# Earlier field stages in the step order, and four table buffers instead of two for the one-hot lookups of the DLRM tower kernel

A Trainium2 kernel in raw Bass, reviewed for correctness before it was run.

## The reference

~~~python
import numpy as np
import jax
import jax.numpy as jnp
def _softmax(x, axis=-1):
    return jax.nn.softmax(x, axis=axis)
def _gelu(x):
    return jax.nn.gelu(x, approximate=True)
def _silu(x):
    return jax.nn.silu(x)
def _sigmoid(x):
    return jax.nn.sigmoid(x)
def _layernorm(x, axis=-1, eps=1e-05):
    m = jnp.mean(x, axis=axis, keepdims=True)
    v = jnp.var(x, axis=axis, keepdims=True)
    return (x - m) / jnp.sqrt(v + eps)
def _scatter_add(tgt, idx, src, axis=0):
    return tgt.at[idx].add(src)
def _segment_sum(src, seg, n):
    return jax.ops.segment_sum(src, seg, n)
kernel_name = 'mk_dlrm_tower_d1_rec_r8_09b791'
def setup_inputs(seed: int=0):
    np.random.seed(seed)
    _w = jnp.asarray
    def _rec_inputs():
        import jax
        import jax.numpy as jnp
        _tk = jax.random.key(seed)
        dense_ctx = jax.random.normal(jax.random.fold_in(_tk, 190), (512, 16), jnp.float32)
        ids = jnp.stack([jax.random.randint(jax.random.fold_in(_tk, 200 + f), (512,), 0, v, jnp.int32) for f, v in enumerate([1250, 1000, 125000, 1000, 1000, 12500, 1250, 1000, 12500, 1250, 1250, 1250, 12500, 1000, 12500, 125000, 12500, 125000, 1250, 1000, 1250, 1000, 1000, 1000, 1000, 12500, 1250, 1000, 1000, 12500, 1250, 12500])], axis=1)
        tbl_0 = 0.05 * jax.random.normal(jax.random.fold_in(_tk, 500 + 0), (1250, 64), jnp.float32)
        tbl_1 = 0.05 * jax.random.normal(jax.random.fold_in(_tk, 500 + 1), (1000, 64), jnp.float32)
        tbl_2 = 0.05 * jax.random.normal(jax.random.fold_in(_tk, 500 + 2), (125000, 64), jnp.float32)
        tbl_3 = 0.05 * jax.random.normal(jax.random.fold_in(_tk, 500 + 3), (1000, 64), jnp.float32)
        tbl_4 = 0.05 * jax.random.normal(jax.random.fold_in(_tk, 500 + 4), (1000, 64), jnp.float32)
        tbl_5 = 0.05 * jax.random.normal(jax.random.fold_in(_tk, 500 + 5), (12500, 64), jnp.float32)
        tbl_6 = 0.05 * jax.random.normal(jax.random.fold_in(_tk, 500 + 6), (1250, 64), jnp.float32)
        tbl_7 = 0.05 * jax.random.normal(jax.random.fold_in(_tk, 500 + 7), (1000, 64), jnp.float32)
        tbl_8 = 0.05 * jax.random.normal(jax.random.fold_in(_tk, 500 + 8), (12500, 64), jnp.float32)
        tbl_9 = 0.05 * jax.random.normal(jax.random.fold_in(_tk, 500 + 9), (1250, 64), jnp.float32)
        tbl_10 = 0.05 * jax.random.normal(jax.random.fold_in(_tk, 500 + 10), (1250, 64), jnp.float32)
        tbl_11 = 0.05 * jax.random.normal(jax.random.fold_in(_tk, 500 + 11), (1250, 64), jnp.float32)
        tbl_12 = 0.05 * jax.random.normal(jax.random.fold_in(_tk, 500 + 12), (12500, 64), jnp.float32)
        tbl_13 = 0.05 * jax.random.normal(jax.random.fold_in(_tk, 500 + 13), (1000, 64), jnp.float32)
        tbl_14 = 0.05 * jax.random.normal(jax.random.fold_in(_tk, 500 + 14), (12500, 64), jnp.float32)
        tbl_15 = 0.05 * jax.random.normal(jax.random.fold_in(_tk, 500 + 15), (125000, 64), jnp.float32)
        tbl_16 = 0.05 * jax.random.normal(jax.random.fold_in(_tk, 500 + 16), (12500, 64), jnp.float32)
        tbl_17 = 0.05 * jax.random.normal(jax.random.fold_in(_tk, 500 + 17), (125000, 64), jnp.float32)
        tbl_18 = 0.05 * jax.random.normal(jax.random.fold_in(_tk, 500 + 18), (1250, 64), jnp.float32)
        tbl_19 = 0.05 * jax.random.normal(jax.random.fold_in(_tk, 500 + 19), (1000, 64), jnp.float32)
        tbl_20 = 0.05 * jax.random.normal(jax.random.fold_in(_tk, 500 + 20), (1250, 64), jnp.float32)
        tbl_21 = 0.05 * jax.random.normal(jax.random.fold_in(_tk, 500 + 21), (1000, 64), jnp.float32)
        tbl_22 = 0.05 * jax.random.normal(jax.random.fold_in(_tk, 500 + 22), (1000, 64), jnp.float32)
        tbl_23 = 0.05 * jax.random.normal(jax.random.fold_in(_tk, 500 + 23), (1000, 64), jnp.float32)
        tbl_24 = 0.05 * jax.random.normal(jax.random.fold_in(_tk, 500 + 24), (1000, 64), jnp.float32)
        tbl_25 = 0.05 * jax.random.normal(jax.random.fold_in(_tk, 500 + 25), (12500, 64), jnp.float32)
        tbl_26 = 0.05 * jax.random.normal(jax.random.fold_in(_tk, 500 + 26), (1250, 64), jnp.float32)
        tbl_27 = 0.05 * jax.random.normal(jax.random.fold_in(_tk, 500 + 27), (1000, 64), jnp.float32)
        tbl_28 = 0.05 * jax.random.normal(jax.random.fold_in(_tk, 500 + 28), (1000, 64), jnp.float32)
        tbl_29 = 0.05 * jax.random.normal(jax.random.fold_in(_tk, 500 + 29), (12500, 64), jnp.float32)
        tbl_30 = 0.05 * jax.random.normal(jax.random.fold_in(_tk, 500 + 30), (1250, 64), jnp.float32)
        tbl_31 = 0.05 * jax.random.normal(jax.random.fold_in(_tk, 500 + 31), (12500, 64), jnp.float32)
        _rk = jax.random.fold_in(_tk, 7)
        W_top1 = 0.0441942 * jax.random.normal(jax.random.fold_in(_tk, 801), (512, 512), jnp.float32)
        W_top2 = 0.0441942 * jax.random.normal(jax.random.fold_in(_tk, 802), (512, 256), jnp.float32)
        W_top3 = 0.0625 * jax.random.normal(jax.random.fold_in(_tk, 803), (256, 1), jnp.float32)
        b_top1 = jnp.zeros((512,), jnp.float32)
        b_top2 = jnp.zeros((256,), jnp.float32)
        return (dense_ctx, ids, tbl_0, tbl_1, tbl_2, tbl_3, tbl_4, tbl_5, tbl_6, tbl_7, tbl_8, tbl_9, tbl_10, tbl_11, tbl_12, tbl_13, tbl_14, tbl_15, tbl_16, tbl_17, tbl_18, tbl_19, tbl_20, tbl_21, tbl_22, tbl_23, tbl_24, tbl_25, tbl_26, tbl_27, tbl_28, tbl_29, tbl_30, tbl_31, W_top1, b_top1, W_top2, b_top2, W_top3)
    dense_ctx, ids, tbl_0, tbl_1, tbl_2, tbl_3, tbl_4, tbl_5, tbl_6, tbl_7, tbl_8, tbl_9, tbl_10, tbl_11, tbl_12, tbl_13, tbl_14, tbl_15, tbl_16, tbl_17, tbl_18, tbl_19, tbl_20, tbl_21, tbl_22, tbl_23, tbl_24, tbl_25, tbl_26, tbl_27, tbl_28, tbl_29, tbl_30, tbl_31, W_top1, b_top1, W_top2, b_top2, W_top3 = _rec_inputs()
    def _L0_rec_setup():
        import jax, jax.numpy as jnp
        import numpy as np
        BATCH = 256
        NUM_FIELDS = 32
        EMBED = 64
        NPAIRS = NUM_FIELDS * (NUM_FIELDS - 1) // 2
        ROW, COL = np.triu_indices(NUM_FIELDS, k=1)
        ROW = jnp.asarray(ROW)
        COL = jnp.asarray(COL)
        key = jax.random.key(seed)
        k1, k2 = jax.random.split(key)
        emb_inputs = jax.random.normal(k1, (BATCH, NUM_FIELDS, EMBED), dtype=jnp.float32)
        fan_in = NPAIRS * EMBED
        fan_out = EMBED * EMBED
        std = float(np.sqrt(2.0 / (fan_in + fan_out)))
        kernel = jax.random.normal(k2, (EMBED, NPAIRS, EMBED), dtype=jnp.float32) * std
        return {'emb_inputs': emb_inputs, 'kernel': kernel}
    _L0_rec_all = _L0_rec_setup()
    _L0_rec_in = {k: v for k, v in _L0_rec_all.items() if k in ('kernel',)}
    del _L0_rec_all
    return {'dense_ctx': dense_ctx, 'ids': ids, 'tbl_0': tbl_0, 'tbl_1': tbl_1, 'tbl_2': tbl_2, 'tbl_3': tbl_3, 'tbl_4': tbl_4, 'tbl_5': tbl_5, 'tbl_6': tbl_6, 'tbl_7': tbl_7, 'tbl_8': tbl_8, 'tbl_9': tbl_9, 'tbl_10': tbl_10, 'tbl_11': tbl_11, 'tbl_12': tbl_12, 'tbl_13': tbl_13, 'tbl_14': tbl_14, 'tbl_15': tbl_15, 'tbl_16': tbl_16, 'tbl_17': tbl_17, 'tbl_18': tbl_18, 'tbl_19': tbl_19, 'tbl_20': tbl_20, 'tbl_21': tbl_21, 'tbl_22': tbl_22, 'tbl_23': tbl_23, 'tbl_24': tbl_24, 'tbl_25': tbl_25, 'tbl_26': tbl_26, 'tbl_27': tbl_27, 'tbl_28': tbl_28, 'tbl_29': tbl_29, 'tbl_30': tbl_30, 'tbl_31': tbl_31, 'W_top1': W_top1, 'b_top1': b_top1, 'W_top2': W_top2, 'b_top2': b_top2, 'W_top3': W_top3, 'L0_rec_kernel': _L0_rec_in['kernel']}
def reference(dense_ctx, ids, tbl_0, tbl_1, tbl_2, tbl_3, tbl_4, tbl_5, tbl_6, tbl_7, tbl_8, tbl_9, tbl_10, tbl_11, tbl_12, tbl_13, tbl_14, tbl_15, tbl_16, tbl_17, tbl_18, tbl_19, tbl_20, tbl_21, tbl_22, tbl_23, tbl_24, tbl_25, tbl_26, tbl_27, tbl_28, tbl_29, tbl_30, tbl_31, W_top1, b_top1, W_top2, b_top2, W_top3, L0_rec_kernel):
    import jax
    import jax.numpy as jnp
    def _L0_rec_ref(emb_inputs, kernel):
        import jax, jax.numpy as jnp
        import numpy as np
        BATCH = 256
        NUM_FIELDS = 32
        EMBED = 64
        NPAIRS = NUM_FIELDS * (NUM_FIELDS - 1) // 2
        ROW, COL = np.triu_indices(NUM_FIELDS, k=1)
        ROW = jnp.asarray(ROW)
        COL = jnp.asarray(COL)
        p = emb_inputs[:, ROW]
        q = emb_inputs[:, COL]
        kp = jnp.einsum('bpj,ipj->bpi', p, kernel)
        outputs = jnp.sum(kp * q, axis=-1)
        return outputs[:, None, :]
    e = jnp.stack([tbl_0[ids[:, 0]], tbl_1[ids[:, 1]], tbl_2[ids[:, 2]], tbl_3[ids[:, 3]], tbl_4[ids[:, 4]], tbl_5[ids[:, 5]], tbl_6[ids[:, 6]], tbl_7[ids[:, 7]], tbl_8[ids[:, 8]], tbl_9[ids[:, 9]], tbl_10[ids[:, 10]], tbl_11[ids[:, 11]], tbl_12[ids[:, 12]], tbl_13[ids[:, 13]], tbl_14[ids[:, 14]], tbl_15[ids[:, 15]], tbl_16[ids[:, 16]], tbl_17[ids[:, 17]], tbl_18[ids[:, 18]], tbl_19[ids[:, 19]], tbl_20[ids[:, 20]], tbl_21[ids[:, 21]], tbl_22[ids[:, 22]], tbl_23[ids[:, 23]], tbl_24[ids[:, 24]], tbl_25[ids[:, 25]], tbl_26[ids[:, 26]], tbl_27[ids[:, 27]], tbl_28[ids[:, 28]], tbl_29[ids[:, 29]], tbl_30[ids[:, 30]], tbl_31[ids[:, 31]]], axis=1)
    z = _L0_rec_ref(e, L0_rec_kernel)
    z = z.reshape(z.shape[0], -1)
    h = jnp.concatenate([z, dense_ctx], axis=1)
    h = jnp.maximum(h @ W_top1 + b_top1, 0.0)
    h = jnp.maximum(h @ W_top2 + b_top2, 0.0)
    y = h @ W_top3
    return y
_drawn_inputs = setup_inputs
def setup_inputs(seed=0):
    import zlib
    import numpy as np
    out = dict(_drawn_inputs(seed))
    spreads = {'b_top1': (0.0, 0.1), 'b_top2': (0.0, 0.1)}
    factors = {'tbl_0': 8.0,
     'tbl_1': 8.0,
     'tbl_2': 8.0,
     'tbl_3': 8.0,
     'tbl_4': 8.0,
     'tbl_5': 8.0,
     'tbl_6': 8.0,
     'tbl_7': 8.0,
     'tbl_8': 8.0,
     'tbl_9': 8.0,
     'tbl_10': 8.0,
     'tbl_11': 8.0,
     'tbl_12': 8.0,
     'tbl_13': 8.0,
     'tbl_14': 8.0,
     'tbl_15': 8.0,
     'tbl_16': 8.0,
     'tbl_17': 8.0,
     'tbl_18': 8.0,
     'tbl_19': 8.0,
     'tbl_20': 8.0,
     'tbl_21': 8.0,
     'tbl_22': 8.0,
     'tbl_23': 8.0,
     'tbl_24': 8.0,
     'tbl_25': 8.0,
     'tbl_26': 8.0,
     'tbl_27': 8.0,
     'tbl_28': 8.0,
     'tbl_29': 8.0,
     'tbl_30': 8.0,
     'tbl_31': 8.0,
     'L0_rec_kernel': 8.0}
    for name, (base, spread) in spreads.items():
        noise = np.random.default_rng([zlib.crc32(name.encode()), seed]).standard_normal(out[name].shape)
        drawn = base * np.exp(spread * noise) if base else spread * noise
        out[name] = jnp.asarray(drawn.astype(out[name].dtype))
    for name, factor in factors.items():
        out[name] = (out[name] * factor).astype(out[name].dtype)
    return out
~~~

## The kernel before

This version passed the check below.

~~~python
from contextlib import ExitStack
import concourse.bass as bass
from concourse import mybir
F32 = mybir.dt.float32
F32R = mybir.dt.float32r
I32 = mybir.dt.int32
ALU = mybir.AluOpType
ACT = mybir.ActivationFunctionType
P = 128
FIELDS = 32
D = 64
B = 512
BT = B // P
DENSE = 16
STAGES = FIELDS // 2
PAIRS = FIELDS * (FIELDS - 1) // 2
ONE_HOT_STAGES = (0, 2, 4)
SMALL_FIELDS = (1, 3, 4, 7, 13, 19)
SMALL_ROWS, SMALL_P = 1000, 125
SMALL_C = SMALL_ROWS // SMALL_P
H1, H2 = 512, 256
KC1, KC2, NC1, NC2 = 4, H1 // P, H1 // P, H2 // P
DIAG_PAIRS, CHUNK_PAIRS = STAGES, 32
CHUNKS = 1 + (PAIRS - DIAG_PAIRS) // CHUNK_PAIRS
BLOCKS_PER_CHUNK = CHUNK_PAIRS // 4
RAW_BUFS = 2
PARTS_BUFS = 2
SPLIT_BUFS = 6
GATHER_BUFS = 4
PSUM_BUFS = 3
PROD_BUFS = 5
LAG = 2
TILES_PER_CHUNK = 64
ONE_HOT_BUFS = 8
BATCH = 4
BATCHES = KC1 * TILES_PER_CHUNK // BATCH
def field_order():
    small, rest = iter(SMALL_FIELDS), iter(f for f in range(FIELDS) if f not in SMALL_FIELDS)
    return [next(small if place // 2 in ONE_HOT_STAGES else rest) for place in range(FIELDS)]
def pair_of(p, q):
    fields = field_order()
    r, c = sorted((fields[p], fields[q]))
    return r * (FIELDS - 1) - r * (r - 1) // 2 + c - r - 1, r == fields[q]
def pair_order():
    pairs = [pair_of(2 * l, 2 * l + 1) for l in range(STAGES)]
    for l in range(STAGES):
        for k in range(l):
            for c in (2 * l, 2 * l + 1):
                pairs += [pair_of(2 * k, c), pair_of(2 * k + 1, c)]
    return pairs
def chunk_pairs(n):
    return (0, DIAG_PAIRS) if n == 0 else (DIAG_PAIRS + (n - 1) * CHUNK_PAIRS, CHUNK_PAIRS)
def z_row(t, h):
    return P * (t // TILES_PER_CHUNK) + 32 * (t % 4) + 16 * h + (t % TILES_PER_CHUNK) // 4
def steps():
    order = [("fields", 0)]
    for l in range(STAGES):
        stage = [("block", l, k) for k in range(l)] + [("diagonal", l)]
        if l + 1 < STAGES:
            stage.insert(max(0, len(stage) - 9), ("fields", l + 1))
        order += stage
    return order
def tiles_of(step):
    return {"fields": 0, "block": 2, "diagonal": 1}[step[0]]
def z_layout():
    rows, spare, t = [0] * (PAIRS + DENSE), [], 0
    for step in steps():
        if step[0] == "block":
            _, l, k = step
            for c in (2 * l, 2 * l + 1):
                for h in (0, 1):
                    rows[z_row(t, h)] = pair_of(2 * k + h, c)[0]
                t += 1
        elif step[0] == "diagonal":
            l = step[1]
            rows[z_row(t, 0)] = pair_of(2 * l, 2 * l + 1)[0]
            rows[z_row(t, 1)] = PAIRS + l
            spare.append((l, z_row(t, 1)))
            t += 1
    return rows, spare
def split_schedule(order):
    before = {0: [0, 1]}
    n = 2
    for l in range(CHUNKS - 2):
        before.setdefault(order.index(("diagonal", l)) + 1, []).append(n)
        n += 1
    assert n == CHUNKS
    return before
def one_hot_schedule(order):
    before = {0: [(0, 0), (0, 1)]}
    for s, l in enumerate(ONE_HOT_STAGES[1:], 1):
        before.setdefault(order.index(("fields", l - 1)), []).append((s, 0))
        before.setdefault(order.index(("fields", l)) - 2, []).append((s, 1))
    return before
def build(nc, dense_t, ids, small_ids, row_numbers, tables, k_diag_pairs, k_pairs, w1, w2, b1_b2_w3, out):
    order = steps()
    split_before = split_schedule(order)
    one_hot_before = one_hot_schedule(order)
    gather_stages = [l for l in range(STAGES) if l not in ONE_HOT_STAGES]
    gather_no = {l: g for g, l in enumerate(gather_stages)}
    one_hot_no = {l: s for s, l in enumerate(ONE_HOT_STAGES)}
    fields_at = field_order()
    _, spare_rows = z_layout()
    products = [i for i, s in enumerate(order) if s[0] != "fields"]
    product_no = {i: n for n, i in enumerate(products)}
    step_of_tile = [i for i, s in enumerate(order) for _ in range(tiles_of(s))]
    last_tile = {i: t for t, i in enumerate(step_of_tile)}
    stage_products = [sum(1 for s in order if s[0] != "fields" and s[1] <= l) for l in range(STAGES)]
    blocks = [(l, k) for l in range(STAGES) for k in range(l)]
    block_product = {(s[1], s[2]): product_no[i] for i, s in enumerate(order) if s[0] == "block"}
    batches_after = {}
    for b in range(BATCHES):
        batches_after.setdefault(step_of_tile[BATCH * (b + 1) - 1] + LAG, []).append(b)
    per_chunk = TILES_PER_CHUNK // BATCH
    z_after = {i: bs[-1] // per_chunk for i, bs in batches_after.items() if (bs[-1] + 1) % per_chunk == 0}
    with ExitStack() as ctx:
        def sb(name, shape, dt=F32):
            return ctx.enter_context(nc.sbuf_tensor(name, shape, dt))
        def sem(name):
            return ctx.enter_context(nc.semaphore(name))
        half = CHUNK_PAIRS // 2 * D
        ids_sb = sb("ids_sb", [P, BT, FIELDS], I32)
        gathered = sb("gathered", [P, GATHER_BUFS, BT, 2, D])
        k_raw = sb("k_raw", [P, RAW_BUFS, half])
        k_parts = sb("k_parts", [P, PARTS_BUFS, 2, half], F32R)
        k_split = sb("k_split", [P, SPLIT_BUFS, 2 * half], F32R)
        k_diag = sb("k_diag", [P, DIAG_PAIRS * D + D], F32R)
        e_pair = sb("e_pair", [P, STAGES, B])
        e_parts = sb("e_parts", [P, 2, 2, B], F32R)
        e_moving = sb("e_moving", [P, 2, 2, 2, B], F32R)
        prod = sb("prod", [P, PROD_BUFS, 2 * B])
        select = sb("select", [P, 16, 32])
        ident = sb("ident", [P, P])
        one_hot = sb("one_hot", [P, ONE_HOT_BUFS, B], F32R)
        table_parts = k_split[:, SPLIT_BUFS - 1, :].rearrange("p (f n) -> p f n", f=2)
        row_no = sb("row_no", [P, SMALL_C])
        shared = sb("shared", [P, max(KC1 * B + KC1 * H1 + KC2 * H2, 2 * len(SMALL_FIELDS) * B)])
        z_sb = shared[:, 0:KC1 * B].rearrange("p (c b) -> p c b", c=KC1)
        w1_sb = shared[:, KC1 * B:KC1 * (B + H1)].rearrange("p (c n) -> p c n", c=KC1)
        w2_sb = shared[:, KC1 * (B + H1):KC1 * (B + H1) + KC2 * H2].rearrange("p (c n) -> p c n", c=KC2)
        small_raw = shared[:, 0:len(SMALL_FIELDS) * B].rearrange("p (f n) -> p f n", n=B)
        ids_all = shared[:, len(SMALL_FIELDS) * B:2 * len(SMALL_FIELDS) * B].bitcast(I32).rearrange(
            "p (f b) -> p f b", b=B)
        columns = sb("columns", [P, NC1 + 2 * NC2])
        b1_sb = columns[:, 0:NC1]
        b2_sb = columns[:, NC1:NC1 + NC2]
        w3_sb = columns[:, NC1 + NC2:]
        h1_sb = e_pair[:, 0:NC1, :]
        h2_sb = e_pair[:, NC1:NC1 + NC2, :]
        y_sb = e_pair[0:1, NC1 + NC2, :]
        slots = [ctx.enter_context(nc.psum_tensor(f"slot{i}", [P, 2 * B], F32)) for i in range(PSUM_BUFS)]
        z_ps = [ctx.enter_context(nc.psum_tensor(f"z_ps{i}", [P, B], F32)) for i in range(2)]
        ids_in = sem("ids_in")
        k_raw_in = [sem(f"k_raw_in{i}") for i in range(RAW_BUFS)]
        k_diag_in = sem("k_diag_in")
        k_split_in = [sem(f"k_split_in{i}") for i in range(SPLIT_BUFS)]
        row_no_in = sem("row_no_in")
        small_in = [sem(f"small_in{s}") for s in range(len(ONE_HOT_STAGES))]
        gather_in = [sem(f"gather_in{i}") for i in range(GATHER_BUFS)]
        weights_in = sem("weights_in")
        dense_in = [sem(f"dense_in{kc}") for kc in range(KC1)]
        y_out = sem("y_out")
        zeros_made = sem("zeros_made")
        consts_made = sem("consts_made")
        select_made = sem("select_made")
        k_hi_made = sem("k_hi_made")
        k_lo_made = sem("k_lo_made")
        table_hi_made = sem("table_hi_made")
        table_lo_made = sem("table_lo_made")
        one_hots_made = sem("one_hots_made")
        one_hots_used = sem("one_hots_used")
        fields_turned = sem("fields_turned")
        e_hi_made = sem("e_hi_made")
        e_pair_made = sem("e_pair_made")
        e_sum_made = sem("e_sum_made")
        e_moved = sem("e_moved")
        e_lo_made = sem("e_lo_made")
        forms_made = sem("forms_made")
        products_made = sem("products_made")
        sums_made = sem("sums_made")
        z_copied = sem("z_copied")
        h1_summed = sem("h1_summed")
        h1_made = sem("h1_made")
        h2_summed = sem("h2_summed")
        h2_made = sem("h2_made")
        y_summed = sem("y_summed")
        y_copied = sem("y_copied")
        def split_place(n):
            return k_split[:, (n - 1) % SPLIT_BUFS, :] if n else k_diag[:, 0:DIAG_PAIRS * D]
        def split_landed(eng, n):
            if n == 0:
                eng.wait_ge(k_diag_in, 64)
            else:
                eng.wait_ge(k_split_in[(n - 1) % SPLIT_BUFS], 64 * ((n - 1) // SPLIT_BUFS + 1))
        def raw(n):
            return k_raw[:, n % RAW_BUFS, 0:chunk_pairs(n)[1] // 2 * D]
        def part(n, which):
            return k_parts[:, n % PARTS_BUFS, which, 0:chunk_pairs(n)[1] // 2 * D]
        def pair_made(eng, l):
            if l in one_hot_no:
                eng.wait_ge(e_sum_made, 2 * (one_hot_no[l] + 1))
            else:
                eng.wait_ge(e_pair_made, gather_no[l] + 1)
        def free_slot(eng, i):
            if i < PSUM_BUFS:
                return
            old = order[i - PSUM_BUFS]
            if old[0] != "fields":
                eng.wait_ge(products_made, product_no[i - PSUM_BUFS] + 1)
            elif old[1] in one_hot_no:
                eng.wait_ge(e_moved, 8 * (old[1] + 1))
            else:
                pair_made(eng, old[1])
        def h_ps(n):
            return slots[(len(order) + n // 2) % PSUM_BUFS][:, (n % 2) * B:(n % 2 + 1) * B]
        block = ctx.enter_context(nc.Block())
        @block.sync
        def _(sp):
            def move(to, of):
                return sp.dma_start(to.bitcast(F32), of.bitcast(F32))
            def load(n):
                if n >= RAW_BUFS:
                    sp.wait_ge(k_lo_made, n - RAW_BUFS + 1)
                src = k_diag_pairs if n == 0 else k_pairs[n - 1]
                sp.dma_start(raw(n), src).then_inc(k_raw_in[n % RAW_BUFS], 16)
            def bring_k(n):
                sp.wait_ge(k_lo_made, n + 1)
                if n == SPLIT_BUFS:
                    sp.wait_ge(one_hots_used, SMALL_C * len(SMALL_FIELDS))
                if n > SPLIT_BUFS:
                    last = blocks[(n - SPLIT_BUFS) * BLOCKS_PER_CHUNK - 1]
                    sp.wait_ge(forms_made, block_product[last] + 1)
                cols = chunk_pairs(n)[1] // 2 * D
                landed = k_split_in[(n - 1) % SPLIT_BUFS] if n else k_diag_in
                for which in (0, 1):
                    for h in (0, 1):
                        move(split_place(n)[which * D:(which + 1) * D, h * cols:(h + 1) * cols],
                             part(n, which)[h * D:(h + 1) * D, :]).then_inc(landed, 16)
            def dense(kc):
                sp.wait_ge(z_copied, kc + 1)
                for l, row in spare_rows:
                    if row // P == kc:
                        sp.dma_start(z_sb[row % P:row % P + 1, kc, :], dense_t[l:l + 1, :]).then_inc(dense_in[kc], 16)
            def small_loads(s):
                sp.dma_start(ids_all[:, 2 * s:2 * s + 2, :].rearrange("p f b -> p (f b)"),
                             small_ids[s:s + 1, :].broadcast_to([P, 2 * B])).then_inc(small_in[s], 16)
                for n in (2 * s, 2 * s + 1):
                    sp.dma_start(small_raw[0:SMALL_P, n, :], tables[SMALL_FIELDS[n]].rearrange(
                        "(p c) d -> p (c d)", c=SMALL_C)).then_inc(small_in[s], 16)
            sp.dma_start(ids_sb[:], ids.rearrange("(t p) f -> p t f", p=P)).then_inc(ids_in, 16)
            sp.dma_start(row_no[0:SMALL_P, :], row_numbers).then_inc(row_no_in, 16)
            small_loads(0)
            for n in range(RAW_BUFS):
                load(n)
            for s in range(1, len(ONE_HOT_STAGES)):
                small_loads(s)
            for i in range(len(order) + LAG):
                for n in split_before.get(i, []):
                    bring_k(n)
                    if n + RAW_BUFS < CHUNKS:
                        load(n + RAW_BUFS)
                if i < len(order) and order[i] == ("diagonal", STAGES - 4):
                    sp.dma_start(w1_sb, w1.rearrange("(c p) n -> p c n", p=P)).then_inc(weights_in, 16)
                    sp.dma_start(w2_sb, w2.rearrange("(c p) n -> p c n", p=P)).then_inc(weights_in, 16)
                    sp.dma_start(columns[:], b1_b2_w3).then_inc(weights_in, 16)
                if i in z_after:
                    dense(z_after[i])
            sp.wait_ge(y_copied, 1)
            sp.dma_start(out.rearrange("b o -> o b"), y_sb).then_inc(y_out, 16)
            sp.wait_ge(y_out, 16)
        @block.gpsimd
        def _(pool):
            nc.gpsimd.memset(ident[:], 0.0).then_inc(zeros_made, 1)
            pool.wait_ge(zeros_made, 1)
            nc.gpsimd.affine_select(out=ident[:], in_=ident[:], compare_op=ALU.not_equal, fill=1.0, base=0,
                                    pattern=[[-1, P]], channel_multiplier=1).then_inc(consts_made, 1)
            pool.wait_ge(ids_in, 16)
            for g, l in enumerate(gather_stages):
                if g >= GATHER_BUFS:
                    pool.wait_ge(fields_turned, g - GATHER_BUFS + 1)
                for f in (0, 1):
                    for t in range(BT):
                        field = fields_at[2 * l + f]
                        nc.gpsimd.indirect_dma_start(
                            gathered[:, g % GATHER_BUFS, t, f, :], None, tables[field],
                            bass.IndirectOffsetOnAxis(ap=ids_sb[:, t, field:field + 1], axis=0),
                        ).then_inc(gather_in[g % GATHER_BUFS], 16)
        @block.scalar
        def _(act):
            def k_hi(n):
                act.wait_ge(k_raw_in[n % RAW_BUFS], 16 * (n // RAW_BUFS + 1))
                if n >= PARTS_BUFS:
                    split_landed(act, n - PARTS_BUFS)
                nc.scalar.copy(part(n, 0), raw(n)).then_inc(k_hi_made, 1)
            def table_hi(s, f):
                n = 2 * s + f
                act.wait_ge(small_in[s], 3 * 16)
                if s > 0:
                    act.wait_ge(one_hots_used, SMALL_C * (n - 1))
                to = table_parts[0:SMALL_P, f, :].rearrange("p (c w d) -> p c w d", w=2, d=D)[:, :, 0, :]
                nc.scalar.copy(to, small_raw[0:SMALL_P, n, :].rearrange("p (c d) -> p c d", d=D)).then_inc(
                    table_hi_made, 1)
            def moving_free(l):
                if l >= 2:
                    act.wait_ge(forms_made, stage_products[l - 2])
                if l - 2 in one_hot_no:
                    pair_made(act, l - 2)
            def one_hot_fields(i, l):
                moving_free(l)
                for f in (0, 1):
                    act.wait_ge(one_hots_used, SMALL_C * (2 * one_hot_no[l] + f + 1))
                    for which in (0, 1):
                        for h in (0, 1):
                            nc.scalar.copy(e_moving[h * D:(h + 1) * D, l % 2, f, which, :],
                                           slots[i % PSUM_BUFS][which * D:(which + 1) * D, f * B:(f + 1) * B],
                                           ).then_inc(e_moved, 1)
            def fields(i, l):
                ps, g = slots[i % PSUM_BUFS], gather_no[l]
                act.wait_ge(fields_turned, g + 1)
                nc.scalar.copy(e_parts[:, g % 2, 0, :], ps[:, 0:B]).then_inc(e_hi_made, 1)
                nc.scalar.copy(e_pair[:, l, :], ps[:, 0:B]).then_inc(e_pair_made, 1)
                act.wait_ge(e_hi_made, g + 1)
                moving_free(l)
                for which in (0, 1):
                    if which == 1:
                        act.wait_ge(e_lo_made, g + 1)
                    for f in (0, 1):
                        for h in (0, 1):
                            nc.scalar.copy(e_moving[h * D:(h + 1) * D, l % 2, f, which, :],
                                           e_parts[f * D:(f + 1) * D, g % 2, which, :]).then_inc(e_moved, 1)
            for i in range(len(order) + LAG):
                for s, f in one_hot_before.get(i, []):
                    table_hi(s, f)
                for n in split_before.get(i, []):
                    k_hi(n)
                if i < len(order) and order[i][0] == "fields":
                    (one_hot_fields if order[i][1] in one_hot_no else fields)(i, order[i][1])
                if i in z_after:
                    kc = z_after[i]
                    act.wait_ge(sums_made, (kc + 1) * per_chunk)
                    nc.scalar.copy(z_sb[:, kc, :], z_ps[kc % 2][:]).then_inc(z_copied, 1)
            act.wait_ge(weights_in, 3 * 16)
            for n in range(0, NC1, 2):
                act.wait_ge(h1_summed, n + 1)
                nc.scalar.activation(h1_sb[:, n, :], h_ps(n), ACT.Relu, bias=b1_sb[:, n:n + 1]).then_inc(h1_made, 1)
            act.wait_ge(h2_summed, 1)
            nc.scalar.activation(h2_sb[:, 0, :], h_ps(NC1), ACT.Relu, bias=b2_sb[:, 0:1]).then_inc(h2_made, 1)
            act.wait_ge(y_summed, 1)
            nc.scalar.copy(y_sb, z_ps[0][0:1, :]).then_inc(y_copied, 1)
        @block.vector
        def _(dve):
            nc.vector.memset(select[:], 0.0).then_inc(select_made, 1)
            flat = select[:].rearrange("p s m -> p (s m)")
            dve.wait_ge(select_made, 1)
            nc.vector.memset(flat[0:D, 0:16 * 32:33], 1.0).then_inc(select_made, 1)
            nc.vector.memset(flat[D:P, 16:16 * 32:33], 1.0).then_inc(select_made, 1)
            nc.vector.memset(k_diag[:, DIAG_PAIRS * D:].bitcast(F32), 0.0).then_inc(select_made, 1)
            def k_lo(n):
                dve.wait_ge(k_hi_made, n + 1)
                nc.vector.tensor_tensor(part(n, 1), raw(n), part(n, 0), ALU.subtract).then_inc(k_lo_made, 1)
            def one_hots(s, f):
                n = 2 * s + f
                dve.wait_ge(table_hi_made, n + 1)
                parts = table_parts[0:SMALL_P, f, :].rearrange("p (c w d) -> p c w d", w=2, d=D)
                nc.vector.tensor_tensor(parts[:, :, 1, :], small_raw[0:SMALL_P, n, :].rearrange("p (c d) -> p c d", d=D),
                                        parts[:, :, 0, :], ALU.subtract).then_inc(table_lo_made, 1)
                if n == 0:
                    dve.wait_ge(row_no_in, 16)
                for m in range(SMALL_C * n, SMALL_C * (n + 1)):
                    if m >= ONE_HOT_BUFS:
                        dve.wait_ge(one_hots_used, m - ONE_HOT_BUFS + 1)
                    c = m % SMALL_C
                    nc.vector.tensor_scalar(one_hot[0:SMALL_P, m % ONE_HOT_BUFS, :], ids_all[0:SMALL_P, n, :],
                                            row_no[0:SMALL_P, c:c + 1], None, ALU.is_equal).then_inc(one_hots_made, 1)
            def one_hot_sum(l):
                dve.wait_ge(e_moved, 8 * (l + 1))
                for f in (0, 1):
                    parts = e_moving[f * D:(f + 1) * D, l % 2, f, :, :]
                    nc.vector.tensor_tensor(e_pair[f * D:(f + 1) * D, l, :], parts[:, 0, :], parts[:, 1, :],
                                            ALU.add).then_inc(e_sum_made, 1)
            def fields_lo(l):
                g = gather_no[l]
                pair_made(dve, l)
                if g >= 2:
                    dve.wait_ge(e_moved, 8 * (gather_stages[g - 2] + 1))
                nc.vector.tensor_tensor(e_parts[:, g % 2, 1, :], e_pair[:, l, :], e_parts[:, g % 2, 0, :],
                                        ALU.subtract).then_inc(e_lo_made, 1)
            def product(i):
                n, step = product_no[i], order[i]
                ps, to = slots[i % PSUM_BUFS], prod[:, n % PROD_BUFS, :]
                dve.wait_ge(forms_made, n + 1)
                if n >= PROD_BUFS:
                    dve.wait_ge(sums_made, last_tile[products[n - PROD_BUFS]] // BATCH + 1)
                k = step[2] if step[0] == "block" else step[1]
                pair_made(dve, k)
                if step[0] == "block":
                    other = e_pair[:, k, :].unsqueeze(1).broadcast_to([P, 2, B])
                    nc.vector.tensor_tensor(to.rearrange("p (f b) -> p f b", f=2), ps[:].rearrange("p (f b) -> p f b", f=2),
                                            other, ALU.mult).then_inc(products_made, 1)
                else:
                    nc.vector.tensor_tensor(to[0:D, 0:B], ps[0:D, 0:B], e_pair[0:D, k, :],
                                            ALU.mult).then_inc(products_made, 1)
            waiting = None
            for i in range(len(order)):
                for s, f in one_hot_before.get(i, []):
                    one_hots(s, f)
                for n in split_before.get(i, []):
                    k_lo(n)
                if order[i][0] == "fields":
                    if order[i][1] in one_hot_no:
                        continue
                    waiting = order[i][1]
                    if order[i + 1][1] >= waiting:
                        fields_lo(waiting)
                        waiting = None
                else:
                    if order[i][1] in one_hot_no and (order[i] == ("block", order[i][1], 0) or order[i][1] == 0):
                        one_hot_sum(order[i][1])
                    product(i)
                    if waiting is not None:
                        fields_lo(waiting)
                        waiting = None
            dve.wait_ge(weights_in, 3 * 16)
            for n in range(1, NC1, 2):
                dve.wait_ge(h1_summed, n + 1)
                nc.vector.tensor_scalar(h1_sb[:, n, :], h_ps(n), b1_sb[:, n:n + 1], 0.0, ALU.add,
                                        ALU.max).then_inc(h1_made, 1)
            dve.wait_ge(h2_summed, 2)
            nc.vector.tensor_scalar(h2_sb[:, 1, :], h_ps(NC1 + 1), b2_sb[:, 1:2], 0.0, ALU.add,
                                    ALU.max).then_inc(h2_made, 1)
        @block.tensor
        def _(pe):
            def one_hot_products(i, l):
                free_slot(pe, i)
                for f in (0, 1):
                    n = 2 * one_hot_no[l] + f
                    pe.wait_ge(table_lo_made, n + 1)
                    for c in range(SMALL_C):
                        m = SMALL_C * n + c
                        pe.wait_ge(one_hots_made, m + 1)
                        nc.tensor.matmul(slots[i % PSUM_BUFS][:, f * B:(f + 1) * B],
                                         table_parts[0:SMALL_P, f, c * 2 * D:(c + 1) * 2 * D],
                                         one_hot[0:SMALL_P, m % ONE_HOT_BUFS, :],
                                         start=(c == 0), stop=(c == SMALL_C - 1)).then_inc(one_hots_used, 1)
            def turn(i, l):
                g = gather_no[l]
                pe.wait_ge(gather_in[g % GATHER_BUFS], 2 * BT * 16 * (g // GATHER_BUFS + 1))
                free_slot(pe, i)
                for t in range(BT):
                    rows = gathered[:, g % GATHER_BUFS, t, :, :].rearrange("p f d -> p (f d)")
                    last = nc.tensor.transpose(slots[i % PSUM_BUFS][:, t * P:(t + 1) * P], rows, ident[:])
                last.then_inc(fields_turned, 1)
            def form(ps, weights, l, f):
                nc.tensor.matmul(ps, weights, e_moving[:, l % 2, f, 0, :], start=True, stop=False)
                return nc.tensor.matmul(ps, weights, e_moving[:, l % 2, f, 1, :], start=False, stop=True)
            def forms(i):
                step, ps = order[i], slots[i % PSUM_BUFS]
                l = step[1]
                free_slot(pe, i)
                pe.wait_ge(e_moved, 8 * (l + 1))
                if step[0] == "block":
                    b = blocks.index((l, step[2]))
                    n, at = 1 + b // BLOCKS_PER_CHUNK, b % BLOCKS_PER_CHUNK
                    split_landed(pe, n)
                    for f in (0, 1):
                        col = (2 * at + f) * 2 * D
                        last = form(ps[:, f * B:(f + 1) * B], split_place(n)[:, col:col + 2 * D], l, f)
                else:
                    split_landed(pe, 0)
                    last = form(ps[:, 0:B], k_diag[:, l * D:(l + 2) * D], l, 1)
                last.then_inc(forms_made, 1)
            def sums(b):
                pe.wait_ge(products_made, product_no[step_of_tile[BATCH * (b + 1) - 1]] + 1)
                kc, u = b // per_chunk, b % per_chunk
                if kc >= 2 and u == 0:
                    pe.wait_ge(z_copied, kc - 1)
                for t in range(BATCH * b, BATCH * (b + 1)):
                    i = step_of_tile[t]
                    h = t - (last_tile[i] + 1 - tiles_of(order[i]))
                    rows = P if order[i][0] == "block" else D
                    g = 32 * (t % BATCH)
                    last = nc.tensor.matmul(z_ps[kc % 2][g:g + 32, :], select[0:rows, u, :],
                                            prod[0:rows, product_no[i] % PROD_BUFS, h * B:(h + 1) * B],
                                            start=(u == 0), stop=(u == per_chunk - 1), skip_group_check=True)
                last.then_inc(sums_made, 1)
            pe.wait_ge(consts_made, 1)
            pe.wait_ge(select_made, 4)
            for i in range(len(order) + LAG):
                if i < len(order):
                    if order[i][0] == "fields":
                        (one_hot_products if order[i][1] in one_hot_no else turn)(i, order[i][1])
                    else:
                        forms(i)
                for b in batches_after.get(i, []):
                    sums(b)
            pe.wait_ge(weights_in, 3 * 16)
            pe.wait_ge(products_made, len(products))
            for kcs in ((0, 1, 2), (3,)):
                pe.wait_ge(z_copied, kcs[-1] + 1)
                for kc in kcs:
                    pe.wait_ge(dense_in[kc], 16 * sum(row // P == kc for _, row in spare_rows))
                for n in range(NC1):
                    for kc in kcs:
                        last = nc.tensor.matmul(h_ps(n), w1_sb[:, kc, n * P:(n + 1) * P], z_sb[:, kc, :],
                                                start=(kc == 0), stop=(kc == KC1 - 1))
                    if kcs[-1] == KC1 - 1:
                        last.then_inc(h1_summed, 1)
            pe.wait_ge(h1_made, NC1)
            for m in range(NC2):
                for kc in range(KC2):
                    last = nc.tensor.matmul(h_ps(NC1 + m), w2_sb[:, kc, m * P:(m + 1) * P], h1_sb[:, kc, :],
                                            start=(kc == 0), stop=(kc == KC2 - 1))
                last.then_inc(h2_summed, 1)
            pe.wait_ge(h2_made, NC2)
            for m in range(NC2):
                last = nc.tensor.matmul(z_ps[0][0:1, :], w3_sb[:, m:m + 1], h2_sb[:, m, :],
                                        start=(m == 0), stop=(m == NC2 - 1))
            last.then_inc(y_summed, 1)
def kernel(**inputs):
    import numpy as np
    import concourse.bacc as bacc
    from concourse.bass_utils import run_bass_kernel_spmd
    arrays = {name: np.ascontiguousarray(a) for name, a in inputs.items()}
    laid = {f"tbl_{f}": arrays[f"tbl_{f}"] for f in range(FIELDS)}
    laid["ids"] = arrays["ids"]
    laid["small_ids"] = np.ascontiguousarray(arrays["ids"].T[list(SMALL_FIELDS)]).reshape(-1, 2 * B)
    laid["row_numbers"] = np.arange(SMALL_ROWS, dtype=np.float32).reshape(SMALL_P, SMALL_C)
    laid["dense_t"] = np.ascontiguousarray(arrays["dense_ctx"].T)
    k_all = arrays["L0_rec_kernel"]
    k = np.stack([k_all[:, n, :].T if turned else k_all[:, n, :] for n, turned in pair_order()], axis=1)
    def chunks(pairs, count):
        return np.ascontiguousarray(pairs.reshape(D, count, 2, -1).transpose(1, 2, 0, 3).reshape(count, P, -1))
    laid["k_diag_pairs"] = chunks(k[:, :DIAG_PAIRS], 1)[0]
    laid["k_pairs"] = chunks(k[:, DIAG_PAIRS:], CHUNKS - 1)
    laid["w1"] = np.ascontiguousarray(arrays["W_top1"][z_layout()[0]])
    laid["w2"] = arrays["W_top2"]
    vectors = [arrays[n].reshape(-1, P) for n in ("b_top1", "b_top2", "W_top3")]
    laid["b1_b2_w3"] = np.ascontiguousarray(np.concatenate(vectors).T)
    nc = bacc.Bacc("TRN2", target_bir_lowering=False, num_devices=1)
    ap = {n: nc.dram_tensor(n, a.shape, mybir.dt.from_np(a.dtype), kind="ExternalInput").ap() for n, a in laid.items()}
    out = nc.dram_tensor("y", (B, 1), F32, kind="ExternalOutput").ap()
    build(nc, ap["dense_t"], ap["ids"], ap["small_ids"], ap["row_numbers"], [ap[f"tbl_{f}"] for f in range(FIELDS)], ap["k_diag_pairs"], ap["k_pairs"],
          ap["w1"], ap["w2"], ap["b1_b2_w3"], out)
    r = run_bass_kernel_spmd(nc, [laid], core_ids=[0])
    return r.results[0]["y"]
~~~

## The change

The change brings the first field stages forward, so that field stages 2 to 5 are made further ahead of the products that use them. The split tables behind the one-hot stages get four buffers (`TABLE_BUFS = 4`) laid over the last two places of `k_split`. ScalarE can then make the high halves of the first four tables at the start, while VectorE makes the low halves and the one-hots on a schedule of its own. The DMAs that bring kernel chunks 5 and 6 into those two places wait until every one-hot product is done.

~~~diff
--- before.py
+++ after.py
@@ -31,8 +31,9 @@
 PROD_BUFS = 5
 LAG = 2
 TILES_PER_CHUNK = 64
 ONE_HOT_BUFS = 8
+TABLE_BUFS = 4
 BATCH = 4
 BATCHES = KC1 * TILES_PER_CHUNK // BATCH
 def field_order():
     small, rest = iter(SMALL_FIELDS), iter(f for f in range(FIELDS) if f not in SMALL_FIELDS)
@@ -52,12 +53,14 @@
     return (0, DIAG_PAIRS) if n == 0 else (DIAG_PAIRS + (n - 1) * CHUNK_PAIRS, CHUNK_PAIRS)
 def z_row(t, h):
     return P * (t // TILES_PER_CHUNK) + 32 * (t % 4) + 16 * h + (t % TILES_PER_CHUNK) // 4
 def steps():
-    order = [("fields", 0)]
+    order = [("fields", 0), ("fields", 1)]
     for l in range(STAGES):
         stage = [("block", l, k) for k in range(l)] + [("diagonal", l)]
-        if l + 1 < STAGES:
+        if l < 4:
+            stage.insert(min(l, 1), ("fields", l + 2))
+        elif 5 <= l < STAGES - 1:
             stage.insert(max(0, len(stage) - 9), ("fields", l + 1))
         order += stage
     return order
 def tiles_of(step):
@@ -86,17 +89,17 @@
         n += 1
     assert n == CHUNKS
     return before
 def one_hot_schedule(order):
+    f = [order.index(("fields", l)) for l in range(STAGES)]
     before = {0: [(0, 0), (0, 1)]}
-    for s, l in enumerate(ONE_HOT_STAGES[1:], 1):
-        before.setdefault(order.index(("fields", l - 1)), []).append((s, 0))
-        before.setdefault(order.index(("fields", l)) - 2, []).append((s, 1))
+    for at,x in ((f[1],(1,0)),(f[2],(1,1)),(f[3],(2,0)),(f[4],(2,1))): before.setdefault(at,[]).append(x)
     return before
 def build(nc, dense_t, ids, small_ids, row_numbers, tables, k_diag_pairs, k_pairs, w1, w2, b1_b2_w3, out):
     order = steps()
     split_before = split_schedule(order)
     one_hot_before = one_hot_schedule(order)
+    table_before = {0: [(0, 0), (0, 1), (1, 0), (1, 1)], order.index(("fields", 2)): [(2, 0), (2, 1)]}
     gather_stages = [l for l in range(STAGES) if l not in ONE_HOT_STAGES]
     gather_no = {l: g for g, l in enumerate(gather_stages)}
     one_hot_no = {l: s for s, l in enumerate(ONE_HOT_STAGES)}
     fields_at = field_order()
@@ -131,9 +134,9 @@
         prod = sb("prod", [P, PROD_BUFS, 2 * B])
         select = sb("select", [P, 16, 32])
         ident = sb("ident", [P, P])
         one_hot = sb("one_hot", [P, ONE_HOT_BUFS, B], F32R)
-        table_parts = k_split[:, SPLIT_BUFS - 1, :].rearrange("p (f n) -> p f n", f=2)
+        table_parts = k_split[:, SPLIT_BUFS - TABLE_BUFS // 2:, :].rearrange("p a (f n) -> p (a f) n", f=2)
         row_no = sb("row_no", [P, SMALL_C])
         shared = sb("shared", [P, max(KC1 * B + KC1 * H1 + KC2 * H2, 2 * len(SMALL_FIELDS) * B)])
         z_sb = shared[:, 0:KC1 * B].rearrange("p (c b) -> p c b", c=KC1)
         w1_sb = shared[:, KC1 * B:KC1 * (B + H1)].rearrange("p (c n) -> p c n", c=KC1)
@@ -224,9 +227,9 @@
                 src = k_diag_pairs if n == 0 else k_pairs[n - 1]
                 sp.dma_start(raw(n), src).then_inc(k_raw_in[n % RAW_BUFS], 16)
             def bring_k(n):
                 sp.wait_ge(k_lo_made, n + 1)
-                if n == SPLIT_BUFS:
+                if SPLIT_BUFS - TABLE_BUFS // 2 < n <= SPLIT_BUFS:
                     sp.wait_ge(one_hots_used, SMALL_C * len(SMALL_FIELDS))
                 if n > SPLIT_BUFS:
                     last = blocks[(n - SPLIT_BUFS) * BLOCKS_PER_CHUNK - 1]
                     sp.wait_ge(forms_made, block_product[last] + 1)
@@ -294,11 +297,11 @@
                 nc.scalar.copy(part(n, 0), raw(n)).then_inc(k_hi_made, 1)
             def table_hi(s, f):
                 n = 2 * s + f
                 act.wait_ge(small_in[s], 3 * 16)
-                if s > 0:
-                    act.wait_ge(one_hots_used, SMALL_C * (n - 1))
-                to = table_parts[0:SMALL_P, f, :].rearrange("p (c w d) -> p c w d", w=2, d=D)[:, :, 0, :]
+                if n >= TABLE_BUFS:
+                    act.wait_ge(one_hots_used, SMALL_C * (n - TABLE_BUFS + 1))
+                to = table_parts[0:SMALL_P, n % TABLE_BUFS, :].rearrange("p (c w d) -> p c w d", w=2, d=D)[:, :, 0, :]
                 nc.scalar.copy(to, small_raw[0:SMALL_P, n, :].rearrange("p (c d) -> p c d", d=D)).then_inc(
                     table_hi_made, 1)
             def moving_free(l):
                 if l >= 2:
@@ -328,9 +331,9 @@
                         for h in (0, 1):
                             nc.scalar.copy(e_moving[h * D:(h + 1) * D, l % 2, f, which, :],
                                            e_parts[f * D:(f + 1) * D, g % 2, which, :]).then_inc(e_moved, 1)
             for i in range(len(order) + LAG):
-                for s, f in one_hot_before.get(i, []):
+                for s, f in table_before.get(i, []):
                     table_hi(s, f)
                 for n in split_before.get(i, []):
                     k_hi(n)
                 if i < len(order) and order[i][0] == "fields":
@@ -360,9 +363,9 @@
                 nc.vector.tensor_tensor(part(n, 1), raw(n), part(n, 0), ALU.subtract).then_inc(k_lo_made, 1)
             def one_hots(s, f):
                 n = 2 * s + f
                 dve.wait_ge(table_hi_made, n + 1)
-                parts = table_parts[0:SMALL_P, f, :].rearrange("p (c w d) -> p c w d", w=2, d=D)
+                parts = table_parts[0:SMALL_P, n % TABLE_BUFS, :].rearrange("p (c w d) -> p c w d", w=2, d=D)
                 nc.vector.tensor_tensor(parts[:, :, 1, :], small_raw[0:SMALL_P, n, :].rearrange("p (c d) -> p c d", d=D),
                                         parts[:, :, 0, :], ALU.subtract).then_inc(table_lo_made, 1)
                 if n == 0:
                     dve.wait_ge(row_no_in, 16)
@@ -438,9 +441,9 @@
                     for c in range(SMALL_C):
                         m = SMALL_C * n + c
                         pe.wait_ge(one_hots_made, m + 1)
                         nc.tensor.matmul(slots[i % PSUM_BUFS][:, f * B:(f + 1) * B],
-                                         table_parts[0:SMALL_P, f, c * 2 * D:(c + 1) * 2 * D],
+                                         table_parts[0:SMALL_P, n % TABLE_BUFS, c * 2 * D:(c + 1) * 2 * D],
                                          one_hot[0:SMALL_P, m % ONE_HOT_BUFS, :],
                                          start=(c == 0), stop=(c == SMALL_C - 1)).then_inc(one_hots_used, 1)
             def turn(i, l):
                 g = gather_no[l]
~~~

## The check

The check is the build for the chip, then a run in the instruction-level simulator with its race detector on. The run must end, and the outputs must be finite and agree with the reference within bounds. The ways it can end:

A. it passes
B. a data race: two accesses to the same memory (SBUF, PSUM or DRAM) that nothing orders, a PSUM bank conflict among them
C. a semaphore race: a wait that different increments can meet, or an increment or clear that is not ordered with a wait and can change what the wait sees
D. deadlock or hang: instructions wait on each other for ever, whether the build finds the cycle, the simulator stops, or the run times out
E. NaN or inf turns up in an output or on the way
F. wrong values: finite, but they differ from the reference by more than the check allows
G. a read of memory that was never written or still holds another tile's data, or an access out of bounds
H. the build refuses the kernel: no space, an operand or instruction that the hardware rules do not allow, or a check of the builder such as low-precision accumulation
I. the chip stops the program with an error

## The review, before the run

**New order.** `steps()` gives F0 F1 F2 D0 B10 F3 D1 B20 F4 B21 D2 B30 F5 B31 B32 D3 B40..B43 D4, at indices 0 to 20, then F6 at 21. F0 to F15 each occur once. Products keep their relative order, so `z_layout`, `blocks` and the w1 row permutation are unchanged. The old order also put F6 at 21, so only the first 21 steps need tracing.

**Table buffers over `k_split`.** `k_split[:, SPLIT_BUFS - TABLE_BUFS // 2:, :]` is places 4 and 5. Each splits into two runs of 1024 = 8·2·64 columns. The strides 2048 and 1024 merge, so the rearrange is legal.
- Tables 0, 1, 4, 5 use place 4; tables 2 and 3 use place 5.
- Chunk n goes to place (n-1)%6, so chunks 5 and 6 are the first to overwrite them. `if SPLIT_BUFS - TABLE_BUFS // 2 < n <= SPLIT_BUFS` covers exactly n = 5, 6 and waits for 48 one-hot matmuls, which is all of them.
- PE waits `table_lo_made` and VectorE waits `table_hi_made`, so the 48 also orders the ScalarE and VectorE accesses before those DMAs.
- Reuse: n=4 waits `one_hots_used` ≥ 8 and n=5 waits ≥ 16, the ends of tables 0 and 1.
- All three users index `n % TABLE_BUFS`.

**One-hot ring.** VectorE makes tables 0 and 1 at step 0, table 2 at 1, 3 at 2, 4 at 5 and 5 at 8. For m=16..23 it waits used 9..16 (PE F0). For m=24..31 it waits 17..24 (first half of F2). For m=32..39 it waits 25..32 (F2 done). For m=40..47 it waits 33..40 (first half of F4). PE can always reach these counts.

**Place deserving least trust: F2 before D0.** ScalarE at F2 waits `forms_made` ≥ 1 and `e_sum_made` ≥ 2.
- PE's D0 is step 3. It needs slot 0 (`e_moved` ≥ 8, from F0) and `k_diag_in`, neither of which depends on ScalarE's F2.
- VectorE's `one_hot_sum(0)` at step 3 needs only `e_moved` ≥ 8. No cycle.
- F3 waits for 3 forms (D1, step 6), and PE gets there on `e_moved` ≥ 24 from F2.
- F4 waits for 6 forms (D2, step 10) and `e_sum_made` ≥ 4 (step 7). PE first needs F4's moves at step 11, for slot 2.
- F5 waits for 10 forms (D3, step 15). D3 needs slot 0, and `e_pair_made` ≥ 3 is signalled before `moving_free`. No cycle.

**Deferred `fields_lo`.** F1 is followed by F2, and 2 ≥ 1, so the low part is made at once. F3 waits behind D1 and F5 behind B31, whose forms need only earlier moves. The one-hot `continue` never strands `waiting`.

**`e_moving`, `e_parts`.** Parity reuse is guarded by `stage_products[l - 2]`, computed from the order, and by `pair_made(act, l - 2)` for VectorE's sums. For F5, ScalarE has already waited `e_lo_made` ≥ 1, and VectorE waits `e_moved` ≥ 16.

**PSUM slots.** `free_slot` follows `order[i-3]`: step 5 waits F2's moves (24), step 8 F3's pair copy, step 11 F4's moves (40), step 15 F5's pair copy. Freeing on the pair copy relies on ScalarE's in-order copies, as the earlier version did. Slots take six banks and `z_ps` two.

**`prod` and sums.** Batches 0 to 3 run at PE steps 8, 11, 15, 17. Product 5 (step 10) needs sums 1, product 8 (step 14) needs 2, product 10 (step 16) needs 3, and product 12 (step 18) needs 4. Each batch's own inputs are earlier.

**Chunk loads.** k_hi/k_lo of 2, 3, 4, 5, 6 fall at steps 4, 7, 11, 16, 21. Chunk 5 is first used in stage 8. The wait for 48 is met at PE step 8, long before sync's step 16.

**Shared area.** The w1 and w2 loads follow sync's wait for 48, so `small_raw` and `ids_all` are finished with.

**Numerics, space, dtypes.** Same operands, same accumulation order and no new allocation.

Chances: A 92, B 2.5, C 0.5, D 3, E 0.3, F 0.7, G 0.4, H 0.5, I 0.1.

Forecast: A

## The result

The version passed the check.

## An earlier try

An earlier version of this change failed with a data race:

~~~text
RaceCondition: Single-core race (core 0)
READ(gathered) without proper synchronization with prior op WRITE(gathered) that updates gather_in0 to 272, but this READ only waited on gather_in0 >= 256. The prior op is SDMA packets on SWDGE queue 0 (qPoolDynamic) engines 0,1,2,3,4,5,6,7,8,9,10,11,12,13,14,15 (#64 on engine 0).
Prior Instruction I-417 :  PL DMACopy out=[dt.float32@gathered_set:[[2048, 128], [1, 64]]] in=[dt.float32@tbl_22_set:[[64, 1000], [1, 64]], dt.int32@ids_sb_set+22:[[128, 128], [1, 1]], R[Pool_last_index_415]] queue=qPoolDynamic mode=Copy oob_is_err=True cce_op=AluOpType.bypass single_packet=False ant_dge_precooked=False  update:S[gather_in0]+=16
Current Instruction I-1896 :  PE Matmult wait:S[products_made]>=19 out=[dt.float32@slot2_set:[[1024, 128], [1, 128]]] in=[dt.float32@ident_set:[[128, 128], [1, 128]], dt.float32@gathered_set:[[2048, 128], [1, 128]]] start_tensor_calc=True stop_tensor_calc=True is_transpose=True tile_size=(128, 128) tile_position=(0, 0) 
~~~

From that version to this one:

~~~diff
--- before.py
+++ after.py
@@ -59,10 +59,8 @@
         stage = [("block", l, k) for k in range(l)] + [("diagonal", l)]
         if l < 4:
             stage.insert(min(l, 1), ("fields", l + 2))
-        elif 5 <= l < STAGES:
-            if l == 5: stage.insert(0, ("fields", 6))
-            if l + 1 < STAGES and l > 5: stage.insert(max(0, len(stage) - 9), ("fields", l + 1))
-        if l==5: stage.insert(4, ("fields", 7))
+        elif 5 <= l < STAGES - 1:
+            stage.insert(max(0, len(stage) - 9), ("fields", l + 1))
         order += stage
     return order
 def tiles_of(step):
~~~

## Which parts matter

Each of these was run through the same check:

- the change without its part at lines 56 to 93 (from `order = [("fields", 0)]`) of the kernel before: passed the check
- the change without its part at lines 298 to 332 (from `if s > 0:`) of the kernel before: read memory that it had not written, or went out of bounds ("RuntimeError: Attempt to read data for sbuf tensor k_split (id: 10) accessed memory that's uninitialized")

## Why

The new order is safe for the counters because every field stage occurs once and in stage order. `fields_turned`, `e_moved` and `e_pair_made` are running counts, and the waits on them assume this. The new `steps()` places F0 and F1 first. F2 to F5 come from `stage.insert(min(l, 1), ("fields", l + 2))` for l = 0 to 3, and F6 to F15 from `elif 5 <= l < STAGES - 1:`. At l = 4 nothing is inserted, since F5 is already placed.

The earlier try shows the slip. It inserted F6 and F7 at l = 5, and its rule for `l > 5` inserted F7 again at l = 6.
- Counted out, the first F7 is step 25 and the second is step 29, on slot 2. `free_slot` there asks for product 18 plus one. That matches the reported `products_made>=19` and `slot2`.
- F7 is gather 4, in buffer 0. Its wait is 2·4·16·2 = 256.
- Gather 8 refills buffer 0 after `pool.wait_ge(fields_turned, g - GATHER_BUFS + 1)`, which is 5. The first F7 already brings the count to 5, after F1, F3, F5 and F6.
- The gather of `tbl_22` (place 22, stage 11, gather 8) then wrote buffer 0, raising `gather_in0` to 272, unordered with the second F7's read.

The final version removes the duplicate. `elif 4 <= l` would repeat F5 in the same way (not run).

The four table buffers hold because all users agree on the place. ScalarE writes the high half, VectorE reads it and writes the low half, and PE reads both, each at `n % TABLE_BUFS`. `table_hi_made`, then `table_lo_made`, order the three. The run without the ScalarE part confirms this. High halves went to `f`, so table 2's went to run 0, while VectorE looked in run 2. Run 2 is in place 5, which nothing had written. The simulator stopped on an uninitialised read of `k_split`. The message does not name the reader; VectorE's subtract fits, because PE waits for its result.

Reuse is ordered twice. Tables 4 and 5 wait for `one_hots_used` of 8 and 16. ScalarE has already waited for those values in `one_hot_fields` at step 0, while the new table copies come at step 2. The new wait is a plain statement of the rule and is met on arrival in this order.

Chunks 5 and 6 land on places 4 and 5, and `if SPLIT_BUFS - TABLE_BUFS // 2 < n <= SPLIT_BUFS:` waits for all 48 one-hot matmuls. There is a second chain: VectorE's `k_lo(5)` at step 16 follows D3's product, which waits for `forms_made`, and PE issues D3 after F4's matmuls. Dropping that range test for chunk 5 might therefore still pass in this order (not run).

There is no cycle at the early F2. ScalarE waits there for `forms_made` of 1 and two `e_sum_made`. D0 on PE and the sums on VectorE need F0's eight moves and the diagonal chunk, not F2's moves. VectorE's one-hots at steps 1 and 2 wait for `table_hi_made`, which ScalarE raises at step 0, and for matmuls of F0 and of the first half of F2, whose operands come earlier.

The run that reverts the step order and `one_hot_schedule` also passed, so the four buffers do not depend on the new order. The evidence does not settle the new order with two buffers, the `bring_k` line left out alone, or whether the change saves time.

## On a chip

A simulator pass gives no chip timing, so whether the earlier field stages help is shown by nothing here. Freeing a slot on `e_pair_made`, the second of two ScalarE reads of it, rests on the in-order ScalarE queue that the Trainium skill's PSUM page describes; the same page says a real bank collision raises an error and returns wrong data.

## The review in hindsight

The forecast was right. The step that decided it was writing out the new order and stating "F0 to F15 each occur once": the earlier try broke exactly that, and its race followed from the second F7 reading a buffer that the first F7's `fields_turned` had already released. The check that "All three users index `n % TABLE_BUFS`" was the other one that counted, as the run with the ScalarE part left out shows.

There is a real gap. The review never names `gathered`, `gather_in` or `fields_turned`, although field stages moved and these guard the gather buffers. The single-occurrence line and the finding that F6 keeps index 21 cover them only by implication. A line stating that gather g, from 4 on, waits for `fields_turned` of g - 3, which is the turn of gather g - 4 as long as each field stage occurs once and in order, would have covered all four buffers directly.

A smaller point: for the reuse the review names the waits of 8 and 16 in `table_hi`, which are right. It does not add that in this order ScalarE has already waited for both values at step 0.

## What to carry to other kernels

When a change edits a generated order of steps, list the result and check that each step occurs exactly once and in the order the running counters assume; a repeated step can read a buffer that its first run has already released, and its extra increment can release a later buffer one turn too early. When a buffer ring is widened, check that every writer and reader computes its place with the same modulus, because one left on the old index can leave another reading memory nobody wrote. For each wait that guards reuse, look for an earlier wait on the same engine that already implies it, so that the load-bearing one is known.
